# A change to a kernel

A Trainium2 kernel in raw Bass. Each change is traced through the code before it is run; then its result is given, and at the end why.

## The inputs

From the reference program:

~~~python
kernel_name = 'mk_adaln_d1_jaxref_r8_02bd31'
~~~

The reference program's inputs, by name, type and shape:

~~~text
L0_attn_x: float32 [8, 512, 128]
L0_attn_Wq: float32 [128, 128]
L0_attn_Wk: float32 [128, 128]
L0_attn_Wv: float32 [128, 256]
L0_attn_Wg: float32 [128, 256]
L0_attn_gk_w1: float32 [128, 16]
L0_attn_gk_w2: float32 [16, 128]
L0_attn_gk_b: float32 [128]
L0_attn_Wo: float32 [256, 128]
L0_attn_rms_w: float32 [64]
L0_ffn_router_w: float32 [8, 128]
L0_ffn_w1: float32 [8, 512, 128]
L0_ffn_w2: float32 [8, 128, 512]
L0_c: float32 [8, 128]
L0_wmod: float32 [128, 768]
~~~

## The kernel

This version passes the check below. Parts that the changes do not touch are left out, as marked.

~~~python
from contextlib import ExitStack
import numpy as np
import concourse.bass as bass
from concourse import mybir
F32 = mybir.dt.float32
F32R = mybir.dt.float32r
I32, U32 = mybir.dt.int32, mybir.dt.uint32
ALU = mybir.AluOpType
ACT = mybir.ActivationFunctionType
AX = mybir.AxisListType
P = 128
B, T, D = 8, 512, 128
H, HK, HV = 4, 32, 64
DK, DV = H * HK, H * HV
LR = 16
C = T // P
SUB = 32
NS = P // SUB
E, HID = 8, 512
KH = HID // P
# ... lines 21 to 32 left out
RING = 4
NBLK = (TOP * N + E * (BT - 1)) // BT
TURN = 8
EARLY = B - 2
EB = 16
LATE = NBLK - EB
assert EB % TURN == 0 and EB * BT <= TOP * T * EARLY - E * (BT - 1) + BT - 1
TURNS = (LATE - 2) // TURN
START = 1
RW = D + 2
def build_program(nc, x, cT, wmod, wq, wk, wvg, gk_w1, gk_w2, gk_b, wo, rms_w, rwT, w1T, w2T, out):
    rows_dram = nc.dram_tensor("expert_rows", (ROWS, RW), F32, kind="Internal").ap()
    y_dram = nc.dram_tensor("expert_out", (TOP * N, D), F32, kind="Internal").ap()
    with ExitStack() as ctx:
# ... lines 47 to 53 left out
        W2 = sb("W2", [P, E, KH, D])
        Id = sb("Id", [P, P])
        X = sb("X", [P, B, C, D])
# ... lines 57 to 61 left out
        XR = [sb(f"XR{r}", [P, BH, RW]) for r in range(RING)]
# ... lines 63 to 66 left out
        G = [sb(f"G{u}", [P, KH, BT]) for u in range(2)]
        YS = [sb(f"YS{r}", [P, BH, D]) for r in range(TURN)]
# ... lines 69 to 71 left out
        Wmod = sa("Wmod", [P, MODS * D])
        CT = sa("CT", [P, B])
        Wq, Wk = sa("Wq", [P, DK]), sa("Wk", [P, DK])
        Wvg = sa("Wvg", [P, 2 * DV])
        W1k, W2k = sa("W1k", [P, LR]), sa("W2k", [LR, DK])
        Gb, NegGb = sa("Gb", [P, 1]), sa("NegGb", [P, 1])
        Wo = sa("Wo", [P, 2, D])
# ... lines 79 to 92 left out
        PickB = sa("PickB", [B, P])
        RowsAll = Wmod[0:B, 0:2 * D].rearrange("b (j d) -> b j d", j=2)
        Cols = sa("Cols", [P, 4, B])
        WoB = sa("WoB", [P, 2, D])
# ... lines 97 to 100 left out
        Xh = sa("Xh", [P, C, D])
        HT = sa("HT", [P, T])
# ... lines 103 to 106 left out
        Cum = sa("Cum", [P, C, NS, SUB])
# ... lines 108 to 110 left out
        KT = sa("KT", [P, C, NS, P])
        KE = sa("KE", [P, C, P])
        QE = sa("QE", [P, T])
        WoR = QE[:, 0:2 * D].rearrange("p (j d) -> p j d", j=2)
        QB = sa("QB", [P, H, T])
        QS = sa("QS", [P, T])
        VG = sa("VG", [P, C, DV])
        Sg = [sa(f"Sg{u}", [P, C, DV]) for u in range(2)]
        KEt = sa("KEt", [P, 3, P])
        PT = [sa(f"PT{i}", [P, H, P]) for i in range(2)]
        S = [sa(f"S{c}", [P, DV]) for c in range(3)]
        Stmp = sa("Stmp", [P, 2, DV])
        Sgn = Stmp[0:B].rearrange("p a v -> p (a v)").rearrange("p (j d) -> p j d", j=4)
        O = sa("O", [P, C, DV])
        Ms = sa("Ms", [P, 2, C * H])
        OT = sa("OT", [P, 2, T])
        Sq = OT[:].rearrange("p j t -> p (j t)").rearrange("p (c v) -> p c v", c=C)
        H2 = sa("H2", [P, C, D])
# ... lines 129 to 146 left out
        YS += [QB[:].rearrange("p h t -> p (h t)").rearrange("p (r h d) -> p r h d", h=BH, d=D)[:, r] for r in range(EB - TURN)]
        PickAll = KT[0:B].rearrange("b c i p -> b (c i p)")[:, 0:B * P].rearrange("b (k p) -> b k p", k=B)
        a_ctx.close()
        Y = sb("Y", [P, B, TOP, C, D])
        psA = [bank(f"ps{i}") for i in range(8)]
        psT, pjA, pjB, psS0, psS1, psK, psD, psO = psA
        CNT = 3 * C * E
        def is_early(j):
            return isinstance(j, int) and j < EB
        def slot_of(j, r):
            return j if is_early(j) else r
        def slot_free(eng, j, r, turn):
            if not is_early(j):
# ... lines 160 to 165 stand in the diff
            return ((psK, psS1) if is_early(j) else (psK, psT))[r % 2]
        def bank_h(j, r):
# ... lines 168 to 174 stand in the diff
                 "xhat2 xT2 h2T lg_ps lg row_id rk4 sh ex sel sel2 carry count pos_ps slot w01 slotu scat0 scat1 "
                 "w1_in w2_in w_lo cnt_ps tab_row tab_e pad_at padrow pads table decay xt_ps xt_hi xt_lo h_ps "
                 "gelu w1_b y_ps ysum ygb yfin out_dma silu_act silu_dve rk01 rows_ab oT_ps held "
                 "cnt_e cnt_sb xin0 xin1 route place2 ys ids xblk0 xblk1 xblk2 xblk3 ysc0 ysc1 ysc2 ysc3 ysc4 ysc5 ysc6 ysc7 ysc8 xin2 vg oT ").split()
        names += [f"y_in{b}" for b in range(B)]
        s = {n: sem(n) for n in names}
        def wait(eng, name, value):
            if isinstance(value, int) and value <= 0:
                return
            eng.wait_ge(s[name], value)
        block = ctx.enter_context(nc.Block())
        def last(b):
            return isinstance(b, int) and b == B - 1
        def part(piece, which):
            return lambda b, u: piece(b, u, which)
        def pipeline(eng, order, drain, blocks, **piece):
# ... lines 191 to 193 left out
            def turn(t, parity):
                for name, k in steps:
                    if not isinstance(t, int) or 0 <= t + k < B:
# ... lines 197 to 215 left out
        def block_pipeline(a, b, c):
# ... lines 217 to 222 left out
            def early(word):
                if word == "fill":
# ... lines 225 to 241 left out
        def _(sp):
            xv = x.rearrange("b (c p) d -> p b c d", p=P)
            sp.dma_start(CT[:], cT).then_inc(s["c_in"], 16)
            sp.dma_start(X[:, 0, :, :], xv[:, 0, :, :]).then_inc(s["xin0"], 16)
            sp.dma_start(Wmod[:], wmod).then_inc(s["wmod_in"], 16)
            for dst, src in ((Wq, wq), (Wk, wk), (Wvg, wvg), (W1k, gk_w1), (W2k, gk_w2), (Gb, gk_b)):
                sp.dma_start(dst[:], src).then_inc(s["proj_in"], 16)
# ... lines 249 to 251 left out
            sp.dma_start(WoR, wo).then_inc(s["attn_in"], 16)
            sp.dma_start(Rw[:], rwT).then_inc(s["attn_in"], 16)
            for j in range(2):
                sp.dma_start(RmsW[j * HV:(j + 1) * HV, :], rms_w).then_inc(s["attn_in"], 16)
# ... lines 256 to 259 left out
            def first_row(j):
                return sp.value_load(Tab[0:1, 0, j:j + 1] if isinstance(j, int) else Tab[0:1, 0, bass.ds(j, 1)], min_val=0, max_val=SPARE)
# ... lines 262 to 267 left out
            for u in range(2):
                sp.wait_ge(s[f"scat{u}"], 16 * TOP * C * EARLY // 2)
# ... lines 270 to 298 left out
        def _(pool):
            nc.gpsimd.memset(Id[:], 0.0).then_inc(s["ident_a"], 1)
            nc.gpsimd.memset(Causal[:], 1.0).then_inc(s["ident_a"], 1)
            nc.gpsimd.memset(Earlier[:], 1.0).then_inc(s["ident_a"], 1)
            nc.gpsimd.memset(Restart[:], 1.0).then_inc(s["ident_a"], 1)
            nc.gpsimd.memset(Before[:], 1.0).then_inc(s["ident_a"], 1)
            nc.gpsimd.memset(EpsC[:], EPS).then_inc(s["const"], 1)
            nc.gpsimd.memset(FromCarry[:], 1.0).then_inc(s["ident_a"], 1)
            nc.gpsimd.memset(Ones[:], 1.0).then_inc(s["const"], 1)
            pool.wait_ge(s["ident_a"], 6)
            nc.gpsimd.affine_select(out=Id[:], in_=Id[:], compare_op=ALU.not_equal, fill=1.0, base=0,
                                    pattern=[[-1, P]], channel_multiplier=1).then_inc(s["ident"], 1)
            nc.gpsimd.affine_select(out=Causal[:], in_=Causal[:], compare_op=ALU.is_ge, fill=0.0, base=0,
                                    pattern=[[1, P]], channel_multiplier=-1).then_inc(s["const"], 1)
            nc.gpsimd.affine_select(out=Earlier[:], in_=Earlier[:], compare_op=ALU.is_gt, fill=0.0, base=0,
                                    pattern=[[1, P]], channel_multiplier=-1).then_inc(s["const"], 1)
            nc.gpsimd.memset(Restart[:, :, 0:1], 0.0).then_inc(s["const"], 1)
            nc.gpsimd.memset(FromCarry[:, :, 0:1], 0.0).then_inc(s["const"], 1)
            nc.gpsimd.affine_select(out=Before[:], in_=Before[:], compare_op=ALU.is_gt, fill=0.0, base=0,
                                    pattern=[[1, E], [-1, E]], channel_multiplier=0).then_inc(s["const"], 1)
            nc.gpsimd.iota(Place[:], pattern=[[P * TOP * C, B], [C, TOP], [1, C]], base=0, channel_multiplier=TOP * C).then_inc(s["const"], 1)
            nc.gpsimd.iota(RegE[:], pattern=[[REG, E]], base=0, channel_multiplier=0,
                           allow_small_or_imprecise_dtypes=True).then_inc(s["const"], 1)
            nc.gpsimd.iota(Jn[:], pattern=[[1, NBLK]], base=0, channel_multiplier=0,
                           allow_small_or_imprecise_dtypes=True).then_inc(s["const"], 1)
            nc.gpsimd.memset(KT[:], 0.0).then_inc(s["const"], 1)
            nc.gpsimd.memset(Count[:], 0.0).then_inc(s["const"], 1)
            nc.gpsimd.memset(PadRow[:], 0.0).then_inc(s["padrow"], 1)
            pool.wait_ge(s["padrow"], 1)
            nc.gpsimd.iota(PadRow[:, :, D:D + 1].bitcast(I32), pattern=[[P, BH], [0, 1]], base=TOP * N,
                           channel_multiplier=1).then_inc(s["padrow"], 1)
            pool.wait_ge(s["attn_in"], 64)
            nc.gpsimd.tensor_tensor(Wo[:], WoR, RmsW[:].rearrange("p (o i) -> p o i", o=1).to_broadcast([P, 2, D]),
                                    ALU.mult).then_inc(s["wo_fin"], 1)
            def carry_wait():
                nc.gpsimd.tensor_tensor(PadP[:], Id[:, 0:1], Id[:, 0:1], ALU.mult).then_inc(s["held"], 1)
            def scatter(b, u):
                wait(pool, "held", b + 6 if last(b) else b + 2 if isinstance(b, int) and b == EARLY else b)
# ... lines 337 to 346 left out
            def c(j, r, turn):
                wait(pool, "held", j + B if not isinstance(j, int) or j >= 6 else j + B - 1 if j >= 2 else j + B - 2)
# ... lines 349 to 359 left out
        def _(act):
            nc.scalar.preload_act_table_set("natural_log_exp_and_others")
            act.wait_ge(s["c_in"], 16)
# ... lines 363 to 369 left out
            act.wait_ge(s["cols_ps"], 1)
            for j in range(4):
                nc.scalar.activation(Cols[:, j, :], psT[:, j * B:(j + 1) * B], ACT.Identity, bias=float(j % 2)).then_inc(s["cols"], 1)
            act.wait_ge(s["rows_all_ps"], 1)
            nc.scalar.copy(Wmod[0:B, 0:2 * D], psO[0:B, 0:2 * D]).then_inc(s["rows_all"], 1)
# ... lines 375 to 383 left out
            def transpose(b, u):
                wait(act, "cols", 4)
                wait(act, "xT1", b + 1)
                nc.scalar.activation(HT[:], psT[:], ACT.Identity, scale=Cols[:, 1, bass.ds(b, 1)],
                                     bias=Cols[:, 0, bass.ds(b, 1)]).then_inc(s["hT"], 1)
            def query(b, u):
                wait(act, "uT_ps", b + 1)
                wait(act, "g16", b)
                nc.scalar.copy(UT, pjA[0:LR, :]).then_inc(s["uT"], 1)
            def query_copy(b, u):
                wait(act, "q_ps", b + 1)
                wait(act, "qs", b)
                nc.scalar.mul(Q[:], pjB[:], float(HK ** -0.5)).then_inc(s["q_sb"], 1)
            def gates(b, u):
                wait(act, "gl_ps", b + 1)
                wait(act, "cum", b)
                wait(act, "neg_b", 1)
                nc.scalar.activation(GL[:], pjA[:], ACT.Relu, bias=NegGb[:], scale=-1.0).then_inc(s["relu"], 1)
                nc.scalar.activation(Ln1[:], pjA[:], ACT.Abs, bias=Gb[:]).then_inc(s["gl_sb"], 1)
            def keys_copy(b, u):
                wait(act, "k_ps", b + 1)
                wait(act, "ktil", (NS + 1) * b)
                nc.scalar.copy(K[:], pjB[:].rearrange("p (c t) -> p c t", c=C)).then_inc(s["k_sb"], 1)
            def log_gates(b, u):
                wait(act, "gl_sb", b + 1)
# ... lines 409 to 423 stand in the diff
                for i in range(NS):
                    wait(act, "difk", NS * b + i + 1)
                    k = KT[:, :, i, 0:SUB * (i + 1)]
                    nc.scalar.activation(k, k, ACT.Exp, scale=1.0 / GATE_NORM).then_inc(s["expk"], 1)
            def decays(b, u):
                for k in range(2):
                    wait(act, "difq", 2 * b + k + 1)
                    nc.scalar.activation(ExpQ[:, k, :], ExpQ[:, k, :], ACT.Exp, scale=1.0 / GATE_NORM).then_inc(s["expq"], 1)
            def decays_start(b, u):
                wait(act, "qs", b)
                wait(act, "s_st", 3 * b)
                nc.scalar.activation(Decay[:], Cum[:, :, NS - 1, SUB - 1], ACT.Exp, scale=1.0 / GATE_NORM).then_inc(s["decay"], 1)
# ... lines 436 to 441 left out
            def scores(b, u):
                wait(act, "ket_ps", b + 1)
                nc.scalar.copy(KEt[:], psK[:, 0:3 * P].rearrange("p (c k) -> p c k", c=3)).then_inc(s["ket"], 1)
            def output(b, u, half):
                wait(act, "o_ps", C * b + 2 * half + 2)
                wait(act, "at_ps", b)
                nc.scalar.activation(Sq[:, 2 * half:2 * half + 2, :], psO[:].rearrange("p (c v) -> p c v", c=2),
                                     ACT.Square).then_inc(s["sq"], 1)
            def rms(b, u):
                wait(act, "ms", b + 1)
                nc.scalar.activation(Ms[:, 1, :], Ms[:, 0, :], ACT.Ln, scale=1.0 / HV, bias=EpsC[:]).then_inc(s["lnms"], 1)
                wait(act, "lnms", b + 1)
# ... lines 454 to 460 stand in the diff
                                     bias=Cols[:, 2, bass.ds(b, 1)]).then_inc(s["h2T"], 1)
            def rows_back(b, u):
                wait(act, "back_ps", b + 1)
                wait(act, f"scat{u}", (b - u) * (16 * TOP * C // 2))
                h2 = bank_back(b)[:].rearrange("p (o c d) -> p o c d", o=1, c=C).to_broadcast([P, TOP, C, D])
                nc.scalar.copy(HR[u][:, :, :, 0:D], h2).then_inc(s["row_h"], 1)
                nc.scalar.copy(HR[u][:, :, :, D:D + 1].rearrange("p k c o -> p k (c o)").bitcast(I32), Place[:, b, :, :]).then_inc(s["row_id"], 1)
            def rank(b, u):
                wait(act, "sh", b + 1)
                nc.scalar.activation(Sm[:, 1, :, :], Sm[:, 0, :, :], ACT.Exp).then_inc(s["ex"], 1)
            def b(j, r, turn):
                for n in range(HB):
# ... lines 473 to 476 left out
                    nc.scalar.activation(G[r % 2][:, k, :], bank_h(j, r)[n][:].rearrange("p (k t) -> p k t", k=KB),
                                         ACT.Gelu).then_inc(s["gelu"], 1)
            def a(j, r, turn):
                wait(act, "xt_ps", j + 1)
                wait(act, "h_ps", j * HB - HB)
                nc.scalar.copy(XThi[r % 2][:], bank_x(j, r)[:, 0:BT]).then_inc(s["xt_hi"], 1)
# ... lines 483 to 490 left out
                                         scale=Ids[to][:, half, 1:2].bitcast(F32)).then_inc(s["ys"], 1)
            step, early_blocks = block_pipeline(a, b, c)
            def early(word):
                if word in ("exp", "gelu"):
                    nc.scalar.preload_act_table_set({"exp": "natural_log_exp_and_others", "gelu": "gelu_and_others"}[word])
                elif word == "fill_a":
                    a(0, 0, 0)
                    a(1, 1, 0)
                elif word == "fill_b":
                    b(0, 0, 0)
                else:
                    early_blocks(word)
# ... lines 503 to 517 stand in the diff
                     p2_transpose0=part(output_transpose, 0), p2_transpose1=part(output_transpose, 1),
                     p3_norm=norm2, p3_logits=logits, p3_rank=rank)
            run_blocks(act, step)
        @block.vector
        def _(dve):
            v = nc.vector
            dve.wait_ge(s["silu_act"], 3)
            v.scalar_tensor_tensor(SC[:, 3, :], CT[:], 0.0, SC[:, 2, :], ALU.min, ALU.subtract).then_inc(s["silu_dve"], 1)
            dve.wait_ge(s["silu_act"], 4)
            v.tensor_tensor(SilC[:], CT[:], SC[:, 3, :], ALU.mult).then_inc(s["silu_dve"], 1)
            dve.wait_ge(s["silu_dve"], 2)
            v.memset(HeadMask[:], 0.0).then_inc(s["hmask"], 1)
# ... lines 530 to 533 left out
            dve.wait_ge(s["const"], 12)
# ... lines 535 to 549 left out
            def stats1(b, u):
                dve.wait_ge(s[f"xin{b}" if isinstance(b, int) and b < 2 else "xin2"], 16)
                stats(b, 0, X[:, b, :, :], names1)
            def norm1(b, u):
                wait(dve, "xT1", b)
                norm(b, 0, X[:, b, :, :], Xh, names1)
                if isinstance(b, int) and b == 0:
# ... lines 557 to 572 left out
            def values(b, u):
# ... lines 574 to 581 left out
            def differences(b, u):
                wait(dve, "cum", b + 1)
                wait(dve, "sc_ps", C * b)
                for i in range(NS):
                    ref = Cum[:, :, i, SUB // 2 - 1:SUB // 2].to_broadcast([P, C, SUB * (i + 1)])
                    v.tensor_tensor(KT[:, :, i, 0:SUB * (i + 1)], ref,
                                    Cum[:, :, 0:i + 1, :].rearrange("p c i s -> p c (i s)"), ALU.subtract).then_inc(s["difk"], 1)
            def differences_q(b, u):
                wait(dve, "qe", b)
                wait(dve, "ktil", (NS + 1) * b)
                v.tensor_tensor(ExpQ[:, 0, :].rearrange("p (c i s) -> p (c i) s", c=C, i=NS), Cum[:].rearrange("p c i s -> p (c i) s"),
                                Cum[:, :, :, SUB // 2 - 1:SUB // 2].rearrange("p c i s -> p (c i) s").to_broadcast([P, C * NS, SUB]),
                                ALU.subtract).then_inc(s["difq"], 1)
                v.tensor_tensor(ExpQ[:, 1, :].rearrange("p (c t) -> p c t", c=C),
                                Cum[:, :, NS - 1, SUB - 1:SUB].to_broadcast([P, C, P]),
                                Cum[:].rearrange("p c i s -> p c (i s)"), ALU.subtract).then_inc(s["difq"], 1)
                if isinstance(b, int) and b == 0:
                    low_parts(3)
            def keys(b, u, refs):
                wait(dve, "k_sb", b + 1)
                for i in refs:
                    wait(dve, "expk", NS * b + i + 1)
                    k = KT[:, :, i, 0:SUB * (i + 1)]
                    v.tensor_tensor(k, k, K[:, :, 0:SUB * (i + 1)], ALU.mult).then_inc(s["ktil"], 1)
            def keys_end(b, u):
                wait(dve, "expq", 2 * b + 2)
                wait(dve, "ket_ps", b)
                v.tensor_tensor(KE[:], K[:], ExpQ[:, 1, :].rearrange("p (c t) -> p c t", c=C), ALU.mult).then_inc(s["ktil"], 1)
            hm = HeadMask[:].rearrange("p h v -> p (h v)")
            cm = Causal[:].rearrange("p (o t) -> p o t", o=1).to_broadcast([P, H, P])
            def masked(b, u, c):
                wait(dve, "sc_ps", C * b + c + 1)
                if c >= 2:
                    wait(dve, "o_ps", C * b + c - 1)
# ... lines 616 to 622 stand in the diff
                v.tensor_tensor(S[0][:], psD[:, 0:DV], hm, ALU.mult).then_inc(s["s_st"], 1)
                for c in (1, 2):
                    v.tensor_tensor(Stmp[:, c - 1, :], psD[:, DV:2 * DV] if c == 1 else psK[:, 0:DV], hm,
                                    ALU.mult).then_inc(s["s_tmp"], 1)
                for c in (1, 2):
                    wait(dve, "s_tmp", 2 * b + c)
                    wait(dve, "s_st", 3 * b + c)
                    v.scalar_tensor_tensor(S[c][:], S[c - 1][:], Decay[:, c:c + 1], Stmp[:, c - 1, :],
                                           ALU.mult, ALU.add).then_inc(s["s_st"], 1)
            def all_rows():
                dve.wait_ge(s["rows_all"], 1)
                gates, sg, ab = RowsAll, Sgn[:, 0:2, :], Sgn[:, 2:4, :]
# ... lines 635 to 637 left out
                v.scalar_tensor_tensor(ab, gates, 0.25, ab, ALU.max, ALU.max).then_inc(s["rows_mul"], 1)
                dve.wait_ge(s["rows_mul"], 1)
                v.scalar_tensor_tensor(gates, sg, -1.0, ab, ALU.add, ALU.mult).then_inc(s["rows_fin"], 1)
                dve.wait_ge(s["proj_in"], 96)
                v.tensor_scalar(NegGb[:], Gb[:], -1.0, None, ALU.mult).then_inc(s["neg_b"], 1)
            def output_gate(b, u, half):
                wait(dve, "sq", 2 * b + half + 1)
                wait(dve, "vg", C * b + C)
                wait(dve, "oT_ps", 2 * b)
                c = slice(2 * half, 2 * half + 2)
                v.tensor_tensor(O[:, c, :], psO[:].rearrange("p (c v) -> p c v", c=2), Sg[u][:, c, :], ALU.mult).then_inc(s["o_sb"], 1)
            def rms(b, u):
                wait(dve, "sq", 2 * b + 2)
                v.tensor_reduce(Ms[:, 0, :], Sq.rearrange("p c (h v) -> p (c h) v", h=H), axis=AX.X, op=ALU.add).then_inc(s["ms"], 1)
            def rms_norm(b, u):
                wait(dve, "o_sb", 2 * b + 2)
                wait(dve, "rms", b + 1)
                v.tensor_tensor(O[:].rearrange("p c (h v) -> p (c h) v", h=H), O[:].rearrange("p c (h v) -> p (c h) v", h=H),
# ... lines 656 to 664 stand in the diff
                v.tensor_tensor(X[:, b, :, :], psO[:].rearrange("p (c d) -> p c d", c=C), X[:, b, :, :], ALU.add).then_inc(s["x2"], 1)
            def queries(b, u):
                wait(dve, "wo_fin", 1)
                wait(dve, "expq", 2 * b + 1)
                wait(dve, "q_sb", b + 1)
                wait(dve, "qblk", H * b)
                v.tensor_tensor(QE[:], Q[:], ExpQ[:, 0, :], ALU.mult).then_inc(s["qe"], 1)
            def queries_start(b, u):
                wait(dve, "expb", b + 1)
                wait(dve, "o_ps", C * b)
                v.tensor_tensor(QS[:], Q[:], ExpB[:], ALU.mult).then_inc(s["qs"], 1)
            def logits_copy(b, u):
                wait(dve, "lg_ps", b + 1)
                v.tensor_copy(LG[:], psT[:, 0:C * E].rearrange("p (c e) -> p c e", c=C)).then_inc(s["lg"], 1)
            def rank(b, u):
                wait(dve, "lg", b + 1)
                wait(dve, "xT1", b + 3 if not isinstance(b, int) or b < B - 3 else B)
                mine = LG[:].rearrange("p c (e o) -> p c e o", o=1).to_broadcast([P, C, E, E])
                other = LG[:].rearrange("p c (o e) -> p c o e", o=1).to_broadcast([P, C, E, E])
# ... lines 684 to 687 left out
                bf = Before[:].rearrange("p e j -> p (e j)").rearrange("p (o n) -> p o n", o=1).to_broadcast([P, C, E * E])
# ... lines 689 to 691 left out
                v.tensor_tensor(Sm[:, 0, :, :], LG[:], R1[:, 0, :].rearrange("p (c o) -> p c o", o=1).to_broadcast([P, C, E]),
# ... lines 693 to 711 left out
            def softmax(b, u):
# ... lines 713 to 717 left out
                v.tensor_tensor(Sm[:, 3, :, :], Sm[:, 1, :, :], R1[:, 2, :].rearrange("p (c o) -> p c o", o=1).to_broadcast([P, C, E]),
# ... lines 719 to 721 left out
                flat = lambda a: a.rearrange("p c e -> p (c e)").rearrange("p (o n) -> p o n", o=1).to_broadcast([P, TOP, C * E])
# ... lines 723 to 728 left out
                v.tensor_reduce(HR[u][:, :, :, D + 1:D + 2].rearrange("p k c o -> p (k c) o"),
                                Pick[:, 0, :, :, :].rearrange("p k c e -> p (k c) e"), axis=AX.X, op=ALU.add).then_inc(s["w01"], 1)
            def slots(b, u):
                flat = lambda a: a.rearrange("p c e -> p (c e)").rearrange("p (o n) -> p o n", o=1).to_broadcast([P, TOP, C * E])
# ... lines 733 to 736 left out
                v.tensor_tensor(Sm[:, 2, :, :], psT[:, 2 * C * E:3 * C * E].rearrange("p (e c) -> p c e", c=C),
                                RegE[:].rearrange("p (o e) -> p o e", o=1).to_broadcast([P, C, E]), ALU.add).then_inc(s["slot"], 1)
                wait(dve, "slot", b + 1)
# ... lines 740 to 744 left out
                if isinstance(b, int) and b == EARLY - 1:
                    wait(dve, "cnt_e", 1)
                    v.tensor_copy(NbE[:, 0, :], psT[:, CNT:CNT + E]).then_inc(s["cnt_sb"], 1)
                    wait(dve, "cnt_sb", 1)
            chain = [0]
            def link(ins):
                chain[0] += 1
                ins.then_inc(s["table"], 1)
                dve.wait_ge(s["table"], chain[0])
            def early_table():
# ... lines 755 to 761 left out
                over = lambda a: a.rearrange("p (o e) -> p o e", o=1).to_broadcast([P, EB, E])
                jn = Jn[:, 0:EB].rearrange("p (j o) -> p j o", o=1).to_broadcast([P, EB, E])
# ... lines 764 to 772 left out
            def late_counts():
# ... lines 774 to 779 left out
                link(v.tensor_copy(Nb[:, 0, :], psT[:, CNT:CNT + E]))
# ... lines 781 to 788 left out
            def over_late(a):
                return a.rearrange("p (o e) -> p o e", o=1).to_broadcast([P, LATE, E])
            def late_experts():
                jn = Jn[:, 0:LATE].rearrange("p (j o) -> p j o", o=1).to_broadcast([P, LATE, E])
# ... lines 793 to 804 left out
            def a(j, r, turn):
                wait(dve, "h_ps", j * HB - HB)
                at = dve.value_load(Tab[0:1, 1, j:j + 1] if isinstance(j, int) else Tab[0:1, 1, bass.ds(j, 1)],
# ... lines 808 to 811 left out
                v.tensor_copy(Ids[slot_of(j, r)][:], XR[r % RING][:, :, D:RW].bitcast(U32)).then_inc(s["ids"], 1)
                wait(dve, "xt_hi", j + 1)
                v.tensor_tensor(XTlo[r % 2][:], bank_x(j, r)[:, 0:BT], XThi[r % 2][:].bitcast(F32), ALU.subtract).then_inc(s["xt_lo"], 1)
            step, early_blocks = block_pipeline(a, nothing, nothing)
            def early(word):
                if word == "table":
                    early_table()
                elif word == "table2":
                    late_counts()
                elif word == "table3":
                    late_experts()
                elif word == "table4":
                    late_rows()
# ... lines 825 to 835 stand in the diff
                     p1_stats=stats1, p1_norm=norm1, p1_loggates=values, p1_sums=sums, p1_differences=differences,
                     p1_diffq=differences_q, p1_keys01=part(keys, range(0, 2)), p1_keys23=part(keys, range(2, 4)),
                     p1_keysend=keys_end, p2_silu=scores, p2_mask0=part(masked, 0),
                     p2_mask1=part(masked, 1), p2_state=state, p2_wob=gated_wo,
                     p2_out01=part(output_gate, 0), p2_out23=part(output_gate, 1), p1_qe=queries, p1_qs=queries_start,
                     p2_mask2=part(masked, 2), p2_mask3=part(masked, 3),
                     p2_squares=rms, p2_rms=rms_norm, p2_project=project, p3_stats=stats2, p3_norm=norm2,
                     p3_logits=logits_copy, p3_rank=rank, p3_counts=counts,
                     p3_softmax=softmax, p3_slots=slots)
            run_blocks(dve, step)
            dve.wait_ge(s["sc_ps"], C * B)
            v.tensor_copy(PickAll, Id[0:B, 0:B].rearrange("b (k o) -> b k o", o=1).to_broadcast([B, B, P])).then_inc(s["pick_all"], 1)
            dve.wait_ge(s["gb_ps"], 1)
            for b in range(B):
# ... lines 850 to 852 left out
                gb = bank_gb(b).rearrange("p (o d) -> p o d", o=1).to_broadcast([P, C, D])
# ... lines 854 to 856 left out
        @block.tensor
        def _(pe):
            mm = nc.tensor.matmul
            pe.wait_ge(s["wmod_in"], 16)
            pe.wait_ge(s["silu_dve"], 2)
            for i, j in enumerate((0, 1, 3, 4)):
                ins = mm(psT[:, i * B:(i + 1) * B], Wmod[:, j * D:(j + 1) * D], SilC[:], start=True, stop=True)
            ins.then_inc(s["cols_ps"], 1)
            for i, j in enumerate((2, 5)):
                ins = mm(psO[0:B, i * D:(i + 1) * D], SilC[:], Wmod[:, j * D:(j + 1) * D], start=True, stop=True)
            ins.then_inc(s["rows_all_ps"], 1)
            pe.wait_ge(s["ident"], 1)
# ... lines 869 to 875 stand in the diff
            def query(b, u):
                pe.wait_ge(s["proj_in"], 96)
                wait(pe, "hT", b + 1)
                wait(pe, "vg", C * b)
                mm(pjA[0:LR, :], W1k[:], HT[:], start=True, stop=True).then_inc(s["uT_ps"], 1)
            def query_q(b, u):
                mm(pjB[:], Wq[:], HT[:], start=True, stop=True).then_inc(s["q_ps"], 1)
            def gates(b, u):
                wait(pe, "uT", b + 1)
                mm(pjA[:], W2k[:], UT, start=True, stop=True).then_inc(s["gl_ps"], 1)
            def gates_k(b, u):
                wait(pe, "q_sb", b + 1)
                mm(pjB[:], Wk[:], HT[:], start=True, stop=True).then_inc(s["k_ps"], 1)
            def values(b, u, c):
                if c == 0:
                    wait(pe, "gl_sb", b + 1)
# ... lines 892 to 905 stand in the diff
                    ins = mm(ps[:, :, i, :], KT[:, c, i, :], QB[:, :, t0:t0 + SUB], start=True, stop=True)
                ins.then_inc(s["sc_ps"], 1)
            def chunk(b, u, c):
                if c == 0:
                    wait(pe, "qs", b + 1)
                    wait(pe, "x2", b)
                if c == 2:
                    wait(pe, "o_sb", 2 * b + 1)
                o = psO[:, (c % 2) * DV:(c % 2 + 1) * DV]
                wait(pe, "pt", C * b + c + 1)
                if c:
                    wait(pe, "s_st", 3 * b + c)
                    mm(o, QS[:, c * P:(c + 1) * P], S[c - 1][:], start=True, stop=False, skip_group_check=True)
                for h in range(H):
                    ins = mm(o[:, h * HV:(h + 1) * HV], PT[c % 2][:, h, :], VG[:, c, h * HV:(h + 1) * HV],
                             start=(c == 0), stop=(c == 0 or h == H - 1), skip_group_check=True)
                ins.then_inc(s["o_ps"], 1)
# ... lines 923 to 942 stand in the diff
                ins.then_inc(s["ds_ps"], 1)
# ... lines 944 to 952 stand in the diff
                wait(pe, "oT", 2 * b + 2)
                wait(pe, "o_sb", 2 * b + 2)
                for c in range(C):
                    for j in range(2):
                        ins = mm(psO[:, c * P:(c + 1) * P], OT[:, j, c * P:(c + 1) * P], WoB[:, j, :],
                                 start=(j == 0), stop=(j == 1))
                ins.then_inc(s["at_ps"], 1)
            def logits(b, u):
# ... lines 961 to 967 stand in the diff
            def logits_mm(b, u):
                wait(pe, "h2T", b + 1)
                wait(pe, "attn_in", 64)
                for c in range(C):
                    ins = mm(psT[:, c * E:(c + 1) * E], H2T[:, c * P:(c + 1) * P], Rw[:], start=True, stop=True)
                ins.then_inc(s["lg_ps"], 1)
            def rows_back(b, u):
                wait(pe, "s_tmp", 2 * b + 3 if bank_back(b) is psD else 0)
                wait(pe, "lg", b + 1 if bank_back(b) is psT else 0)
                for c in range(C):
                    ins = nc.tensor.transpose(bank_back(b)[:, c * P:(c + 1) * P], H2T[:, c * P:(c + 1) * P], Id[:])
                ins.then_inc(s["back_ps"], 1)
            def rank(b, u):
                wait(pe, "row_h", b + 1 if bank_back(b) is psT else 0)
                wait(pe, "lg", b + 1)
                wait(pe, "count", b + 1)
                if isinstance(b, int) and b in (EARLY - 1, B - 1):
                    mm(psT[:, CNT:CNT + E], Ones[:], Count[:, :, C], start=True, stop=True).then_inc(s["cnt_e" if b < B - 1 else "cnt_ps"], 1)
                pos = psT[:, 2 * C * E:3 * C * E]
                mm(pos, Earlier[:], Sel[:, :, 1:], start=True, stop=False)
                mm(pos, Ones[:], Count[:, :, 0:C], start=False, stop=True).then_inc(s["pos_ps"], 1)
            def expert(j):
                at = Tab[0:1, 1, j:j + 1] if isinstance(j, int) else Tab[0:1, 1, bass.ds(j, 1)]
                return pe.value_load(at, min_val=0, max_val=E - 1)
            def a(j, r, turn):
                wait(pe, f"xblk{r % RING}", turn * (16 * TURN // RING) + 16 * (r // RING + 1))
                wait(pe, "xt_lo", j - 1)
                for half in range(BH):
                    ins = nc.tensor.transpose(bank_x(j, r)[:, half * P:(half + 1) * P], XR[r % RING][:, half, 0:D], Id[:])
                ins.then_inc(s["xt_ps"], 1)
            def b(j, r, turn):
                wait(pe, "xt_lo", j + 1)
                wait(pe, "w1_b", j + 1)
                if not is_early(j):
                    wait(pe, "gelu", (j - 1) * HB)
                for n in range(HB):
                    if is_early(j):
                        wait(pe, "gelu", (j - 1) * HB + n + 1)
                    for i in range(KB):
                        k = n * KB + i
                        o = bank_h(j, r)[n][:, i * BT:(i + 1) * BT]
                        w1 = [W1b[r % 2][:, part, k * P:(k + 1) * P] for part in range(2)]
                        mm(o, w1[0], XThi[r % 2][:], start=True, stop=False)
                        mm(o, w1[0], XTlo[r % 2][:], start=False, stop=False)
                        ins = mm(o, w1[1], XThi[r % 2][:], start=False, stop=True)
                    ins.then_inc(s["h_ps"], 1)
            def c(j, r, turn):
                e = expert(j)
                wait(pe, "ys", j * BH if is_early(j) else j * BH - BH)
                wait(pe, "gelu", j * HB + HB)
                for half in range(BH):
                    t = slice(half * P, (half + 1) * P)
                    for k in range(KH):
                        w2 = W2[:, bass.ds(e, 1), k, :].rearrange("p o d -> p (o d)")
                        ins = mm(bank_y(j, r)[:, half * D:(half + 1) * D], G[r % 2][:, k, t], w2, start=(k == 0), stop=(k == KH - 1))
                ins.then_inc(s["y_ps"], 1)
            step, early_blocks = block_pipeline(a, b, c)
            def early(word):
                if word == "fill":
                    pe.wait_ge(s["tab_e"], 1)
                    pe.wait_ge(s["w2_in"], 16)
                    pe.wait_ge(s["pt"], C * B)
                    pe.wait_ge(s["vg"], C * B)
                    pe.wait_ge(s["s_st"], 3 * B)
                    pe.wait_ge(s["s_tmp"], 2 * B)
# ... lines 1033 to 1047 stand in the diff
            pe.wait_ge(s["tab_e"], 2)
            pe.wait_ge(s["x2"], B)
            pe.wait_ge(s["oT"], 2 * B)
            run_blocks(pe, step)
            pe.wait_ge(s["pick_all"], 1)
            for b in range(B):
                ins = mm(bank_gb(b), PickAll[:, b, :], RowsAll[:, 1, :], start=True, stop=True)
            ins.then_inc(s["gb_ps"], 1)
_INS = ["x", "cT", "wmod", "wq", "wk", "wvg", "gk_w1", "gk_w2", "gk_b", "wo", "rms_w", "rwT", "w1T", "w2T"]
def kernel(**inputs):
    import concourse.bacc as bacc
    from concourse.bass_utils import run_bass_kernel_spmd
    i = {k.removeprefix("L0_"): np.asarray(v) for k, v in inputs.items()}
    laid = {
# ... lines 1062 to 1070 left out
        "wo": i["attn_Wo"].reshape(2, P, D).transpose(1, 0, 2),
# ... lines 1072 to 1074 left out
        "w2T": i["ffn_w2"].reshape(E, D, KH, P).transpose(3, 0, 2, 1).reshape(P, E, HID),
# ... lines 1076 to 1082 left out
    args.append(nc.dram_tensor("out", (B, T, D), F32, kind="ExternalOutput").ap())
# ... lines 1084 to 1086 left out
~~~

## The check

Each version is built for the chip and then run in the instruction-level simulator with its race detector on. The run must end, and the outputs must be finite and agree with the reference within bounds. A version can fail by a data race, a semaphore race, a deadlock, NaN or inf, wrong values, a read of memory that it has not written, or a refusal by the build. The simulator fills memory that was never written with NaN and refuses most reads of bytes that still belong to an earlier tile.

## Change 1, to the kernel above

~~~diff
--- before.py
+++ after.py
@@ -160,6 +160,10 @@
                 wait(eng, f"ysc{r}", (turn - EB // TURN + 1) * (16 * BH))
         def bank_gb(b):
             return (pjA, pjB)[b // 4][:, b % 4 * D:(b % 4 + 1) * D]
+        def bank_values(c):
+            return (pjA, pjB, psS0, psS1)[c]
+        def bank_out(b, j):
+            return (psS0 if last(b) else psK, psO)[j]
         def bank_back(b):
             return psT if isinstance(b, int) and b >= EARLY else psD
         def bank_x(j, r):
@@ -168,7 +172,7 @@
             return (pjA, pjB) if is_early(j) or r % 2 else (psS0, psS1)
         def bank_y(j, r):
             return psD if is_early(j) or r % 2 else psO
-        names = ("c_in wmod_in proj_in attn_in ident_a ident const silu_b cols_ps cols rows_ps rows_mul "
+        names = ("c_in wmod_in proj_in attn_in ident_a ident const silu_b cols_ps cols rows_mul "
                  "rows_fin pick_all gb_ps wo_b back_ps row_h rows_all rows_all_ps neg_b wo_fin bn1 mv1 lnv1 rstd1 xhat1 xT1 hT uT_ps uT q_ps q_sb gl_ps gl_sb k_ps k_sb vg_ps "
                  "relu ex1 ln1 g16 cum difk difq expk expq expb ktil qe hmask qblk qs ket_ps "
                  "ket sc_ps pt ds_ps s_tmp s_st o_ps o_sb sq ms lnms rms onrm at_ps x2 bn2 mv2 lnv2 rstd2 "
@@ -409,15 +413,15 @@
                 nc.scalar.activation(Ln1[:], Ln1[:], ACT.Exp, scale=-1.0).then_inc(s["ex1"], 1)
                 wait(act, "ex1", b + 1)
                 nc.scalar.activation(Ln1[:], Ln1[:], ACT.Ln, bias=1.0).then_inc(s["ln1"], 1)
+            def silu_table(b, u):
+                nc.scalar.preload_act_table_set("silu_and_others")
             def values(b, u, chunks):
-                if 0 in chunks:
-                    nc.scalar.preload_act_table_set("silu_and_others")
                 wait(act, "o_ps", C * b)
                 wait(act, "o_sb", 2 * b - 2)
                 for c in chunks:
                     wait(act, "vg_ps", C * b + c + 1)
-                    nc.scalar.copy(VG[:, c, :], (pjA, pjB)[c % 2][:, 0:DV])
-                    nc.scalar.activation(Sg[u][:, c, :], (pjA, pjB)[c % 2][:, DV:], ACT.Silu).then_inc(s["vg"], 1)
+                    nc.scalar.copy(VG[:, c, :], bank_values(c)[:, 0:DV])
+                    nc.scalar.activation(Sg[u][:, c, :], bank_values(c)[:, DV:], ACT.Silu).then_inc(s["vg"], 1)
                 if C - 1 in chunks:
                     nc.scalar.preload_act_table_set("natural_log_exp_and_others")
             def differences(b, u):
@@ -454,7 +458,7 @@
                 nc.scalar.activation(Ms[:, 1, :], Ms[:, 1, :], ACT.Exp, scale=-0.5).then_inc(s["rms"], 1)
             def output_transpose(b, u, j):
                 wait(act, "oT_ps", 2 * b + j + 1)
-                nc.scalar.copy(OT[:, j, :], ((psS0, psO) if last(b) else (psS0, psS1))[j][:]).then_inc(s["oT"], 1)
+                nc.scalar.copy(OT[:, j, :], bank_out(b, j)[:]).then_inc(s["oT"], 1)
             def logits(b, u):
                 wait(act, "xT2", b + 1)
                 nc.scalar.activation(H2T[:], psT[:], ACT.Identity, scale=Cols[:, 3, bass.ds(b, 1)],
@@ -503,15 +507,14 @@
             pipeline(act, (
                 "p2_keysT+0 p1_norm+1 p3_norm-1 p1_transpose+1 "
                 "p2_output01+0 p1_rank+1 p1_query+1 p1_gates+1 p1_keycopy+1 p1_loggates+1 "
-                "p3_logits-1 p2_output23+0 p1_values01+1 p1_values23+1 p2_rms+0 "
-                "p1_differences+1 p1_decays+1 p2_transpose0+0 p2_transpose1+0 p1_starts+1 p3_rank-1 "
-                "p1_keys+1 p3_back-1"),
-                     "p2_keysT:7 p3_norm:6 p2_output01:7 p3_logits:6 p2_output23:7 p3_back:6 "
-                     "fill_a p2_rms:7 gelu fill_b 0 p2_transpose0:7 p2_transpose1:7 1 2 exp p3_rank:6 p3_norm:7 "
+                "p3_logits-1 p2_output23+0 p1_differences+1 p1_decays+1 p1_starts+1 p1_keys+1 p2_rms+0 p1_silu+1 "
+                "p2_transpose0+0 p2_transpose1+0 p1_values01+1 p1_values23+1 p3_rank-1 p3_back-1"),
+                     "p2_keysT:7 p3_norm:6 p2_output01:7 p3_logits:6 p2_output23:7 p3_back:6 p3_rank:6 "
+                     "fill_a p2_rms:7 gelu fill_b 0 p2_transpose0:7 p2_transpose1:7 1 2 exp p3_norm:7 "
                      "gelu 3 4 p3_logits:7 5 p3_back:7 6 exp p3_rank:7 gelu 7-15", early,
                      p1_norm=norm1, p1_transpose=transpose, p1_rank=query, p1_query=query_copy, p1_gates=gates,
                      p1_keycopy=keys_copy, p1_loggates=log_gates, p1_values01=part(values, range(0, 2)),
-                     p1_values23=part(values, range(2, 4)), p1_differences=differences, p1_decays=decays,
+                     p1_values23=part(values, range(2, 4)), p1_silu=silu_table, p1_differences=differences, p1_decays=decays,
                      p1_starts=decays_start, p1_keys=keys,
                      p2_keysT=scores, p2_output01=part(output, 0),
                      p2_output23=part(output, 1), p2_rms=rms, p3_back=rows_back,
@@ -616,7 +619,7 @@
                 v.tensor_tensor(PT[c % 2][:], (psS0, psS1)[c % 2][:].rearrange("p (h t) -> p h t", h=H), cm,
                                 ALU.mult).then_inc(s["pt"], 1)
             def scores(b, u):
-                wait(dve, "rows_ps", b)
+                wait(dve, "ket_ps", b)
                 v.tensor_copy(PickB[:], Id[0:B, bass.ds(b, 1)].to_broadcast([B, P])).then_inc(s["silu_b"], 1)
             def state(b, u):
                 wait(dve, "ds_ps", b + 1)
@@ -656,9 +659,9 @@
                                 Ms[:, 1, :].rearrange("p (n o) -> p n o", o=1).to_broadcast([P, C * H, HV]), ALU.mult).then_inc(s["onrm"], 1)
             def gated_wo(b, u):
                 wait(dve, "wo_fin", 1)
-                wait(dve, "rows_ps", b + 1)
+                wait(dve, "ket", b + 1)
                 wait(dve, "at_ps", b)
-                v.tensor_tensor(WoB[:], Wo[:], psT[:, 0:D].rearrange("p (o d) -> p o d", o=1).to_broadcast([P, 2, D]),
+                v.tensor_tensor(WoB[:], Wo[:], psK[:, 3 * P:4 * P].rearrange("p (o d) -> p o d", o=1).to_broadcast([P, 2, D]),
                                 ALU.mult).then_inc(s["wo_b"], 1)
             def project(b, u):
                 wait(dve, "at_ps", b + 1)
@@ -825,11 +828,11 @@
                 else:
                     early_blocks(word)
             pipeline(dve, (
-                "p1_stats+1 p2_mask0+0 p2_wob+0 p1_norm+1 p2_mask1+0 p2_state+0 p2_out01+0 p3_norm-1 "
+                "p1_stats+1 p2_mask0+0 p1_norm+1 p2_mask1+0 p2_state+0 p2_out01+0 p3_norm-1 "
                 "p2_mask2+0 p2_mask3+0 p1_loggates+1 p1_sums+1 "
-                "p1_differences+1 p2_out23+0 p2_squares+0 p1_diffq+1 p3_logits-1 p2_rms+0 p1_keys01+1 p1_keys23+1 p1_qe+1 "
-                "p3_rank-1 p1_keysend+1 p3_counts-1 p1_qs+1 p2_project+0 p3_softmax-1 p3_slots-1 p3_stats+0 p2_silu+1"),
-                     "p2_mask0:7 p2_wob:7 p2_mask1:7 table p2_state:7 p2_out01:7 p3_norm:6 p2_mask2:7 p2_mask3:7 p2_out23:7 "
+                "p1_differences+1 p1_diffq+1 p2_out23+0 p1_qe+1 p2_squares+0 p1_keys01+1 p2_rms+0 p1_keys23+1 p2_silu+1 "
+                "p3_logits-1 p3_rank-1 p1_keysend+1 p3_counts-1 p1_qs+1 p2_project+0 p2_wob+1 p3_slots-1 p3_stats+0 p3_softmax-1"),
+                     "p2_mask0:7 p3_norm:6 p2_mask1:7 p2_state:7 p2_out01:7 p2_mask2:7 table p2_mask3:7 p2_out23:7 "
                      "p2_squares:7 p3_logits:6 p3_rank:6 fill p2_rms:7 0 p3_counts:6 1 p2_project:7 p3_stats:7 2 "
                      "p3_slots:6 p3_softmax:6 3 p3_norm:7 4 5 p3_logits:7 p3_rank:7 6 p3_counts:7 7 "
                      "p3_slots:7 p3_softmax:7 8 table2 9 table3 10 table4 11-15", early,
@@ -869,7 +872,7 @@
             pe.wait_ge(s["cols"], 4)
             def transpose(b, u):
                 wait(pe, "xhat1", C * b + C)
-                wait(pe, "wo_b", b)
+                wait(pe, "slot", b - 2)
                 for c in range(C):
                     ins = nc.tensor.transpose(psT[:, c * P:(c + 1) * P], Xh[:, c, :], Id[:])
                 ins.then_inc(s["xT1"], 1)
@@ -892,14 +895,15 @@
                 elif c == 1:
                     wait(pe, "k_sb", b + 1)
                 else:
-                    wait(pe, "vg", C * b + c - 1)
-                mm((pjA, pjB)[c % 2][:], HT[:, c * P:(c + 1) * P], Wvg[:], start=True, stop=True).then_inc(s["vg_ps"], 1)
+                    wait(pe, "pt", C * b + c - 3)
+                mm(bank_values(c)[:], HT[:, c * P:(c + 1) * P], Wvg[:], start=True, stop=True).then_inc(s["vg_ps"], 1)
             def score(b, u, c):
                 if c >= 2:
                     wait(pe, "pt", C * b + c - 1)
                 else:
                     wait(pe, "qblk", H * b + H)
-                    wait(pe, "oT", 2 * b)
+                    wait(pe, "vg", C * b + C)
+                    wait(pe, "ktil", (NS + 1) * b + NS)
                 ps = (psS0, psS1)[c % 2][:].rearrange("p (h i t) -> p h i t", h=H, i=NS)
                 for i in range(NS):
                     t0 = c * P + i * SUB
@@ -923,20 +927,18 @@
             def scores(b, u):
                 wait(pe, "ktil", (NS + 1) * b + NS + 1)
                 wait(pe, "s_tmp", 2 * b)
+                wait(pe, "oT", 2 * b)
+                pe.wait_ge(s["rows_fin"], 1)
+                wait(pe, "silu_b", b + 1)
+                mm(psK[:, 3 * P:4 * P], PickB[:], RowsAll[:, 0, :], start=True, stop=True)
                 for c in range(3):
                     ins = nc.tensor.transpose(psK[:, c * P:(c + 1) * P], KE[:, c, :], Id[:])
                 ins.then_inc(s["ket_ps"], 1)
-            def modulation(b, u):
-                pe.wait_ge(s["rows_fin"], 1)
-                wait(pe, "silu_b", b + 1)
-                wait(pe, "slot", b - 1)
-                if isinstance(b, int) and b == EARLY + 1:
-                    wait(pe, "cnt_sb", 1)
-                mm(psT[:, 0:D], PickB[:], RowsAll[:, 0, :], start=True, stop=True).then_inc(s["rows_ps"], 1)
             def state(b, u):
                 wait(pe, "ket", b + 1)
                 wait(pe, "vg", C * b + C)
                 wait(pe, "row_h", b - 1)
+                wait(pe, "wo_b", b + 1)
                 for c in range(3):
                     ds = psD[:, c * DV:(c + 1) * DV] if c < 2 else psK[:, 0:DV]
                     ins = mm(ds, KEt[:, c, :], VG[:, c, 0:DV], start=True, stop=True)
@@ -944,9 +946,10 @@
             def output_transpose(b, u):
                 wait(pe, "onrm", b + 1)
                 wait(pe, "pt", C * b + C)
-                for j, ps in enumerate((psS0, psO) if last(b) else (psS0, psS1)):
+                wait(pe, "s_tmp", 2 * b + 2)
+                for j in range(2):
                     for c in range(C):
-                        ins = nc.tensor.transpose(ps[:, c * P:(c + 1) * P], O[:, c, j * P:(j + 1) * P], Id[:])
+                        ins = nc.tensor.transpose(bank_out(b, j)[:, c * P:(c + 1) * P], O[:, c, j * P:(j + 1) * P], Id[:])
                     ins.then_inc(s["oT_ps"], 1)
             def project(b, u):
                 wait(pe, "wo_b", b + 1)
@@ -961,7 +964,10 @@
                 wait(pe, "xhat2", C * b + C)
                 if not isinstance(b, int) or b < B - 2:
                     wait(pe, "hT", b + 3)
-                wait(pe, "wo_b", b + 2 if not isinstance(b, int) or b < B - 1 else B)
+                if isinstance(b, int) and b >= EARLY:
+                    wait(pe, "slot", b)
+                if isinstance(b, int) and b == EARLY:
+                    wait(pe, "cnt_sb", 1)
                 for c in range(C):
                     ins = nc.tensor.transpose(psT[:, c * P:(c + 1) * P], H2[:, c, :], Id[:])
                 ins.then_inc(s["xT2"], 1)
@@ -1033,15 +1039,14 @@
                 early_blocks(word)
             pipeline(pe, (
                 "p1_transpose+1 p2_chunk1+0 p1_rank+1 p1_query+1 p1_gates+1 p1_keys+1 p3_transpose-1 p2_score2+0 "
-                "p2_score3+0 p2_chunk2+0 p2_chunk3+0 p3_logits-1 p1_values0+1 p1_values1+1 "
-                "p1_values2+1 p1_values3+1 p3_back-1 p2_transpose+0 p2_project+0 p2_keysT+1 p3_rank-1 "
-                "p2_score0+1 p2_score1+1 p2_rows+1 p2_state+1 p2_chunk0+1"),
-                     "p2_chunk1:7 p3_transpose:6 p2_score2:7 p2_score3:7 p2_chunk2:7 p2_chunk3:7 p3_logits:6 p3_back:6 fill 0 "
+                "p2_score3+0 p2_chunk2+0 p2_chunk3+0 p3_logits-1 p1_values0+1 p1_values1+1 p1_values2+1 p1_values3+1 "
+                "p3_back-1 p2_transpose+0 p2_project+0 p2_score0+1 p2_score1+1 p2_keysT+1 p3_rank-1 p2_state+1 p2_chunk0+1"),
+                     "p2_chunk1:7 p2_score2:7 p2_score3:7 p2_chunk2:7 p3_transpose:6 p2_chunk3:7 p3_logits:6 p3_back:6 fill 0 "
                      "p2_transpose:7 1 p3_rank:6 p2_project:7 2 3 p3_transpose:7 4 p3_logits:7 5 p3_back:7 6 p3_rank:7 7-15", early,
                      p1_transpose=transpose, p1_rank=query, p1_query=query_q, p1_gates=gates, p1_keys=gates_k,
                      p1_values0=part(values, 0), p1_values1=part(values, 1), p1_values2=part(values, 2),
                      p1_values3=part(values, 3), p2_keysT=scores, p2_score0=part(score, 0), p2_score1=part(score, 1),
-                     p2_rows=modulation, p2_state=state, p2_chunk0=part(chunk, 0), p2_chunk1=part(chunk, 1),
+                     p2_state=state, p2_chunk0=part(chunk, 0), p2_chunk1=part(chunk, 1),
                      p2_score2=part(score, 2), p2_score3=part(score, 3), p2_chunk2=part(chunk, 2),
                      p2_chunk3=part(chunk, 3), p2_transpose=output_transpose, p2_project=project,
                      p3_transpose=logits, p3_logits=logits_mm, p3_back=rows_back, p3_rank=rank)
~~~

### Trace

1. The hunks, in order.
- `bank_values` (pjA, pjB, psS0, psS1) and `bank_out` (psK and psO; psS0 and psO for the last b) are new, and `rows_ps` leaves `names`.
- ACT: `silu_table` is split from `values`, `values` reads four banks, `output_transpose` reads `bank_out`, and the order and drain are new.
- DVE: `scores` waits on `ket_ps`, `gated_wo` reads psK columns 384 to 511 after `ket`, and the order and drain are new (`p2_wob+1`; softmax goes behind slots).
- PE: `transpose`, `values`, `score`, `scores`, `state`, `output_transpose` and `logits` get new waits. `modulation` goes, its matmul joins `scores`, and the order and drain are new.

2. Names and shapes. All printed uses of `rows_ps` and `p2_rows` are gone, and each word of the new orders has a keyword (`p1_silu=silu_table`). The modulation matmul keeps its operands (8 partitions of `PickB` and `RowsAll`) and writes `psK[:, 3 * P:4 * P]`, the last 512 bytes of that bank. Each of the four values matmuls fills one 512-column bank. DVE still has one PSUM input. These are legal.

3. psS0/psS1 for values. Does `values` c=2 overwrite scores that DVE still reads? In turn t, b=t+1, it waits `pt >= 4b-1 = 4t+3`, which is mask2(t). c=3 waits for 4t+4, which is mask3(t). For b=0 the values are -1 and 0, and both are skipped. Then `score` 0/1 of b overwrites the banks after `wait(pe, "vg", C * b + C)`, when ACT has read all four. pjA and pjB are guarded as before by `gl_sb` and `k_sb`, and their next user `query` waits `vg` 4b. Closed.

4. `score` now runs ahead of `keysT`, which used to supply the KT wait. The new `ktil >= 5b+4` counts four `keys` increments. The fifth is `keysend`, later in DVE order, so the four cannot be met by it. At b=0 it is 4 and at b=7 it is 39. Closed.

5. psK over one b. `scores` writes columns 384 to 511 and then three transposes; `ket_ps` sits on the last, and the Trainium skill's TensorE page says matmuls complete in program order, so it covers the modulation matmul. ACT copies KEt; `gated_wo` waits `ket` b+1, so the ACT and DVE reads do not overlap. `state` waits `wo_b` b+1 before writing psK columns 0 to 255. DVE reads those under `s_tmp`, and `output_transpose` waits `s_tmp` 2b+2 before filling psK. ACT copies it under `oT`, and the next `scores` waits `oT` 2b. Each change of user has its wait, which matters because the PSUM page of the Trainium skill makes a same-bank overlap a collision even at other columns. Closed.

6. Does clearing flags hurt? Modulation and the transposes each stand alone in psK, with nothing accumulating. `start=True` clears only written bits. No loss.

7. psO as the second transpose bank. Before it, ACT squares and DVE `output_gate` read psO. `onrm` b+1 follows `o_sb` 2b+2 and, through `ms`, `sq` 2b+2. `project` then waits `oT` 2b+2 before overwriting psO, and `chunk` 0 of b+1 waits `x2`. Closed.

8. psT. `transpose(t+1)` waits `slot >= t-1`. The last psT reader before it is `slots(t-2)`, which raises `slot` to t-1. `logits(t-1)` follows with `hT` t+2, the read of that transpose. For b=6 and 7 no p1 transpose precedes, and the added `slot` b gives 6 and 7, the ends of slots(5) and slots(6). The count copy of slots(5) is covered by `cnt_sb` at b=6. `rows_back(6)` in psT is released by `row_h` 7 in PE `rank(6)`, before `p3_transpose:7`. Whether left-out lines after `slot` read psT again is not visible, but the printed ones in `slots` read only before it or under `cnt_sb`.

9. Is there a cycle from `p2_wob+1`? In DVE turn t it waits `ket` t+2, which ACT raises first thing in turn t+1. What of DVE's later work (slots(t-1), stats2(t), softmax(t-1)) does that need? ACT's tail is values(t+1), p3_rank(t-1) (needs `sh`, raised earlier on DVE) and p3_back(t-1) (needs `back_ps` and older scatters). PE `keysT(t+1)` needs `silu_b`, `keysend`, `oT` and the prior scores, all earlier. PE `p3_rank(t-1)` needs `count`, raised before wob. `state(t+1)` needs `row_h` t and wob itself. No edge returns.

10. ACT's middle. ACT keys sits in lines left out; if it needs `qe`, DVE gives it after out23(t), which needs the Square that ACT has done. `p2_rms` needs squares, next on DVE. DVE keys01 needs `expk`, issued already. PE's four values need only `pt`, `gl_sb` and `k_sb`, so PE reaches `p2_transpose` before ACT reads values. ACT transposes, then values; PE project then `score0` on `vg`. It advances.

11. First turn t=-1: `keysT(0)` waits `rows_fin`. `all_rows` also raises `neg_b`, needed by ACT gates(0), and `neg_b` follows `rows_fin` on DVE. So it comes before the differences. `silu_b` 1 is raised before `keysend(0)`. wob(0) needs `wo_fin`, from loads alone. No stall.

12. Buffer reuse. PickB of b is rewritten after `ket_ps` b, which follows the matmul of b-1. WoB waits `at_ps` b. VG waits `o_ps` 4b. Sg[u] waits `o_sb` 2b-2, the gates of b-2. KEt(b) is written after PE passed state(b-1). All closed.

13. Activation tables. Exp and Ln users (differences, decays, starts, p2_rms) precede `silu_table`. Only copies and Silu follow it, and copies are in every set by the Trainium skill's ScalarE page. `values` ends by restoring the exp set before p3_rank. In the drain `p3_rank:6` runs before `gelu`, and `exp` precedes `p3_norm:7`.

14. Drain. ACT p3_rank:6 needs DVE p3_rank:6, which precedes DVE fill and depends on logits:6 and squares:7, all fed by earlier ACT steps. PE p3_transpose:6 sits after chunk2:7; ACT p3_logits:6 precedes output23:7, whose chunk3 comes after that transpose. The fill's use of psK follows wo_b 8 and s_tmp 16, while b=7 transposes into psS0. Slots before softmax is the order that the drain of b=6 had already, but in the steady loop the shared scratch lines are left out. Their own waits are unchanged.

15. Dynamic trips. `slot` b-2 and `pt` 4b-1 are non-negative once b is 2 or more, as START = 1 suggests. The change's literal tests on `last(b)` and EARLY concern b=6 and 7 pieces, which the drain names as integers.

16. No fault is found. The riskiest access is the transpose of O into psK, closed by `wait(pe, "s_tmp", 2 * b + 2)` together with `wait(pe, "wo_b", b + 1)` in `state`. What remains open is the softmax/slots scratch and stray uses in left-out lines. A pass is the forecast.

Verdict before the run: it passes the check (chance of passing: 85 in 100).

### Result

The version passed the check. It also gave the right result on a Trainium2 chip.

## Why change 1 passed

A near version failed with a data race:

~~~text
RaceCondition: Single-core race (core 0)
READ(KT) without proper synchronization with prior op WRITE(KT) which is DVE instruction #43, but this READ is only synchronized with DVE instructions through #42.
Prior Instruction I-2458 : DVE TensorTensor wait:S[expk]>=1 out=[dt.float32@KT_set:[[2048, 128], [512, 4], [1, 32]]] in=[dt.float32@KT_set:[[2048, 128], [512, 4], [1, 32]], dt.float32@K_set:[[512, 128], [128, 4], [1, 32]]] op=AluOpType.mult  update:S[ktil]++1
[cut]
~~~

From that version to this one:

~~~diff
--- before.py
+++ after.py
@@ -873,7 +873,5 @@
             def transpose(b, u):
                 wait(pe, "xhat1", C * b + C)
-                wait(pe, "slot", b - 1)
-                if isinstance(b, int) and b == EARLY + 1:
-                    wait(pe, "cnt_sb", 1)
+                wait(pe, "slot", b - 2)
                 for c in range(C):
                     ins = nc.tensor.transpose(psT[:, c * P:(c + 1) * P], Xh[:, c, :], Id[:])
@@ -906,4 +904,5 @@
                     wait(pe, "qblk", H * b + H)
                     wait(pe, "vg", C * b + C)
+                    wait(pe, "ktil", (NS + 1) * b + NS)
                 ps = (psS0, psS1)[c % 2][:].rearrange("p (h i t) -> p h i t", h=H, i=NS)
                 for i in range(NS):
@@ -966,4 +965,8 @@
                 if not isinstance(b, int) or b < B - 2:
                     wait(pe, "hT", b + 3)
+                if isinstance(b, int) and b >= EARLY:
+                    wait(pe, "slot", b)
+                if isinstance(b, int) and b == EARLY:
+                    wait(pe, "cnt_sb", 1)
                 for c in range(C):
                     ins = nc.tensor.transpose(psT[:, c * P:(c + 1) * P], H2[:, c, :], Id[:])
~~~

The change moves `p2_score0+1 p2_score1+1` ahead of `p2_keysT+1` on PE and puts `p1_qe+1` ahead of `p1_keys01+1` on DVE. Before it, `scores` ran first and its `wait(pe, "ktil", (NS + 1) * b + NS + 1)` covered the KT blocks that `score` reads.

In the new order the older wait on `qblk` does not reach the key multiplies. The added `wait(pe, "ktil", (NS + 1) * b + NS)` does: with NS = 4 it asks for 5b + 4, the four writes of `keys`. The fifth increment, from `keysend`, comes later in DVE order.

The near version lacks that line. Its message names the DVE write that waits `S[expk]>=1`, raises `ktil` and covers 32 columns of four chunks: b = 0, i = 0 of `keys`. The reader is cut off; likely it is the first score matmul. It is synchronized only through DVE #42, likely the `QE` multiply reached through `qblk`, one short of #43.

The rule is the message's: a read needs synchronization with the prior write. The other two differing places move psT waits and touch no KT. The version passed the simulator and, separately, gave the right result on a chip.

The trace in hindsight. Step 4 decided it: it saw that `score` now runs ahead of `keysT` and counted `ktil` as 5b + 4, 4 at b = 0 and 39 at b = 7. The near run confirms that this wait is needed. Step 16 ranks the psK transpose as the riskiest access; the passing run executes it, but no run shown takes its waits away.

Step 11 is false in "from loads alone": the Pool multiply that raises `wo_fin` also sits behind `pool.wait_ge(s["ident_a"], 6)` and `pool.wait_ge(s["padrow"], 1)`, met by Pool's own memsets.

Steps 8, 10 and 14 left doubts on left-out lines: other psT readers, ACT `keys`, and scratch shared by softmax and slots. The pass settles them for the checker's run; the chip's right result is separate evidence.

To carry over. When a reorder puts a reader ahead of a neighbour on its queue whose wait used to cover the data, check that a wait still ahead of the reader reaches the writer, directly or through other waits, and count the increments up to the last write it needs.
